# A change to a kernel

A Trainium2 kernel in raw Bass. Each change is traced through the code before it is run; then its result is given, and at the end why.

## The inputs

The reference program's inputs, by name, type and shape:

~~~text
x: float32 [6250, 96]
src: int32 [206250]
dst: int32 [206250]
edge_attr_32: float32 [206250, 32]
L0_gnn_W1_msg: float32 [96, 96]
L0_gnn_W1_edge: float32 [32, 96]
L0_gnn_W1_root: float32 [96, 96]
L0_gnn_b1: float32 [96]
L0_gnn_W2_msg: float32 [96, 96]
L0_gnn_W2_edge: float32 [32, 96]
L0_gnn_W2_root: float32 [96, 96]
L0_gnn_b2: float32 [96]
L1_gnn_W_self1: float32 [96, 96]
L1_gnn_W_neigh1: float32 [96, 96]
L1_gnn_b1: float32 [96]
L1_gnn_W_self2: float32 [96, 96]
L1_gnn_W_neigh2: float32 [96, 96]
L1_gnn_b2: float32 [96]
~~~

## The kernel

This version passes the check below. Parts that the changes do not touch are left out, as marked.

~~~python
import concourse.bass as bass
from concourse import mybir
from contextlib import ExitStack
N = 6250
D = 96
DA = 32
E = 206250
P = 128
CHUNK = P
CPG = 4
GROUP = CPG * CHUNK
GPI = 4
TURN = GPI * GROUP
TURNS = -(-E // TURN)
EP = TURNS * TURN
CHUNKS = EP // CHUNK
GROUPS = EP // GROUP
B = 10
H = B // 2
NT = -(-N // (B * P)) * B
NTURNS = NT // B
HALVES = NT // H
FULL = N // P
REST = N - FULL * P
HI = FULL + 1
PADN = NT * P - 1
ZROW = EP
BIG = 3.3895313892515355e38
EPS = 1e-5
CONVS = 4
MAXC = (0, 1)
WIN = 8
WCH = 4
WIN_CAP = WCH * CHUNK
KEYS = HI * WIN
WB = 7
NWIN = -(-N // WIN)
KB = GPI
KB_STEP = WB - KB
# ... lines 40 to 45 stand in the diff
               w_msg1, w_edge1, w_root1, b1, w_msg2, w_edge2, w_root2, b2,
               s_self1, s_neigh1, sb1, s_self2, s_neigh2, sb2, out):
    fp32 = mybir.dt.float32
    bf16 = mybir.dt.bfloat16
    fp16 = mybir.dt.float16
    i32 = mybir.dt.int32
# ... lines 52 to 54 left out
    ds = bass.ds
    table = nc.dram_tensor("table", (NT * P, D), fp32, kind="Internal").ap()
    scanned_rows = nc.dram_tensor("scanned_rows", (EP + 7, D), fp32, kind="Internal").ap()
    masks = nc.dram_tensor("masks", (2, EP), bf16, kind="Internal").ap()
    slabs = nc.dram_tensor("slabs", (NT, P, HI * P), bf16, kind="Internal").ap()
    ctx = ExitStack()
    with ctx:
        def sb(name, shape, dt=fp32, scope=ctx):
            return scope.enter_context(nc.sbuf_tensor(name, shape, dt))
        def sem(name):
            return ctx.enter_context(nc.semaphore(name))
        ident = sb("ident", [P, P])
# ... lines 67 to 70 left out
        epsc = sb("epsc", [P, 1])
        win_node = sb("win_node", [P, WB], i32)
        win_node_f = sb("win_node_f", [P, WB])
# ... lines 74 to 80 stand in the diff
        deg = sb("deg", [P, NT])
        inv_deg = sb("inv_deg", [P, NT])
        end_row = sb("end_row", [P, NT], i32)
        end_idx = sb("end_idx", [P, B], i32)
# ... lines 85 to 91 stand in the diff
        mv = sb("mv", [P, 2, H, 2])
        std = sb("std", [P, 2, H])
        rstd = sb("rstd", [P, 2, H])
        shift = sb("shift", [P, 2, H])
        featT = sb("featT", [D + 1, 2, H * P])
        msg = sb("msg", [P, B, D])
        row_i = row_first[:, :].bitcast(i32)
# ... lines 99 to 103 left out
        early = ExitStack()
        with early:
            bad = sb("bad", [P, 2], scope=early)
            bad_w = sb("bad_w", [P, WB], scope=early)
            bad_d = sb("bad_d", [P, HI], scope=early)
            krow = sb("krow", [P, KB, WCH, 2 * CHUNK], i32, early)
# ... lines 110 to 115 stand in the diff
                dst_i = sb("dst_i", [P, CHUNKS], i32, lists)
                line = sb("line", [P, CHUNKS], i32, lists)
                prev = sb("prev", [P, CHUNKS], i32, lists)
                hi_b = sb("hi_b", [P, CHUNKS], bf16, lists)
# ... lines 120 to 126 stand in the diff
        kept = hparts[1][:, :, :].bitcast(fp32)[:, :, 0:D]
        sparse = ExitStack()
        with sparse:
            idx = sb("idx", [P, GPI, CPG], i32, sparse)
            rows = sb("rows", [P, GPI, CPG, D], scope=sparse)
            attr = sb("attr", [P, GROUP], scope=sparse)
            mask = sb("mask", [D, GPI, GROUP], bf16, sparse)
            scan = sb("scan", [D, GPI, GROUP], scope=sparse)
            back = sb("back", [P, GPI, CPG * D], scope=sparse)
            hot_lo = sb("hot_lo", [P, GPI * CPG, P], bf16, sparse)
# ... lines 137 to 145 stand in the diff
        ps_back = [psum[:, j, :] for j in (2, 3)]
        ps_win = [psum[:, j, :] for j in (4, 5)]
        ps_deg = psum[:, 6, :]
        ps_cum = psum[:, 7, :]
        ps_turned = [psum[:, j:j + 2, :].rearrange("p a b -> p (a b)") for j in (0, 4)]
        ps_m = [psum[:, j, :] for j in (2, 3)]
        ps_r = [psum[:, j, :] for j in (6, 7)]
        weights_in = sem("weights_in")
        edges_in = sem("edges_in")
        nodes_in = sem("nodes_in")
        zeroed = sem("zeroed")
        masks_made = sem("masks_made")
        masks_stored = sem("masks_stored")
        pool_const = sem("pool_const")
        dve_step = sem("dve_step")
        pool_passed = sem("pool_passed")
        rows_in = sem("rows_in")
        dve_passed = sem("dve_passed")
        act_passed = sem("act_passed")
# ... lines 165 to 170 left out
        rows_known = sem("rows_known")
# ... lines 172 to 182 left out
        slab_stored = sem("slab_stored")
# ... lines 184 to 193 left out
        agg_in = [sem(f"agg_in{h}") for h in range(2)]
        feats_made = sem("feats_made")
        feats_turned = sem("feats_turned")
# ... lines 197 to 203 stand in the diff
        norm_made = sem("norm_made")
        resid_made = sem("resid_made")
        part2_made = sem("part2_made")
        parts_made = sem("parts_made")
        agg_used = sem("agg_used")
        nexts_in = sem("nexts_in")
        lines_in = sem("lines_in")
        slab_in = [sem(f"slab_in{j}") for j in range(SLABS)]
        dense_made = sem("dense_made")
        dense_used = sem("dense_used")
# ... lines 214 to 220 stand in the diff
            return i * GPI + (c * GROUPS + g)
        def win_no(i, c, w):
            return i * GPI + (c * CSLABS * 4 * GPI + w)
        @block.sync
        def _(sp):
            def store_table(c):
                with sp.Fori(0, NTURNS) as i:
                    for h in range(2):
                        sp.wait_ge(prods_taken, half_no(i, c, h) + 3)
                        sp.dma_start(
                            table[ds(i * (B * P) + h * H * P, H * P), :].rearrange("(t p) d -> p t d", p=P),
                            msg[:, h * H:(h + 1) * H, :]).then_inc(table_stored[h], 16)
            def edge_loads(c):
                with sp.Fori(0, TURNS) as i:
                    for g in range(GPI):
                        if g == 0 and c in MAXC:
                            sp.wait_ge(msgs_made, group_no(i, c, GPI))
                            sp.dma_start(attr[:, :], attr_t[ds(i * P, P), :]).then_inc(attr_in, 16)
# ... lines 239 to 267 stand in the diff
            sp.dma_start(row_at[0:P - 1, 1, :], row_at[1:P, 0, :]).then_inc(nexts_in, 16)
            sp.dma_start(row_at[P - 1:P, 1, 0:WB - 1], row_at[0:1, 0, 1:WB]).then_inc(nexts_in, 16)
            store_table(0)
            sp.wait_ge(masks_made, 1)
            sp.dma_start(masks[0, :].rearrange("(p c) -> p c", p=P), mask_max[:, :]).then_inc(masks_stored, 16)
            sp.dma_start(masks[1, :].rearrange("(p c) -> p c", p=P), mask_sum[:, :]).then_inc(masks_stored, 16)
            sp.wait_ge(masks_stored, 32)
            edge_loads(0)
            store_table(1)
            edge_loads(1)
            sp.wait_ge(ok_known, 1)
# ... lines 279 to 287 stand in the diff
                    edge_loads(c)
        @block.gpsimd
        def _(pool):
            def gather_edges(c):
                pool.wait_ge(table_stored[0], 16 * NTURNS * (c + 1) + 16)
                pool.wait_ge(table_stored[1], 16 * NTURNS * (c + 1) + 16)
# ... lines 294 to 325 left out
            def split_messages():
                with pool.Fori(0, NTURNS) as i:
                    for h in range(2):
# ... lines 329 to 331 left out
                        pool.wait_ge(prods_taken, half_no(i, 3, h) + 3)
                        pool.sem_inc(pool_passed, 1)
                        pool.tensor_tensor(m, m, part[0], ALU.subtract).then_inc(resid_made, 1)
                        pool.wait_ge(resid_made, n + (NTURNS + 1))
                        pool.wait_ge(part2_made, n + (NTURNS + 1))
                        pool.sem_inc(pool_passed, 1)
                        pool.tensor_tensor(part[2], m, part[1], ALU.subtract).then_inc(parts_made, 1)
# ... lines 339 to 345 stand in the diff
            pool.memset(zrow[:, :], 0.0)
            pool.memset(w_edge[0][:, :, :], 0.0)
            pool.memset(w_edge[1][:, :, :], 0.0)
# ... lines 349 to 351 left out
            pool.memset(ident[:, :], 0.0).then_inc(pool_const, 1)
            pool.wait_ge(pool_const, 1)
            pool.affine_select(out=ident[:, :], in_=ident[:, :], compare_op=ALU.not_equal, fill=1.0,
                               base=0, pattern=[[-1, P]], channel_multiplier=1)
# ... lines 356 to 362 stand in the diff
            gather_keys(1)
            gather_ends(0)
            pool.wait_ge(rows_known, 2)
            pool.affine_select(out=bad_w[:, :], in_=bad_w[:, :], compare_op=ALU.is_ge, fill=0.0,
                               base=NWIN - 1, pattern=[[-P, WB]], channel_multiplier=-1).then_inc(rows_known, 1)
# ... lines 368 to 376 left out
                    gather_ends(c)
        @block.scalar
        def _(act):
# ... lines 380 to 388 stand in the diff
                th = ds(i * B + h * H, H)
                m = ps_m[h][:, 0:H * D].rearrange("p (t d) -> p t d", d=D)
                slot = msg[:, h * H:(h + 1) * H, :]
                act.wait_ge(prods_made, n + 3)
                if form == "stored":
                    act.wait_ge(table_stored[h], (i + p * NTURNS) * 16 + 16)
                    nc.scalar.copy(slot, m).then_inc(prods_taken, 1)
                if form == "kept":
                    act.sem_inc(act_passed, 1)
                    nc.scalar.copy(kept[:, th, :], m)
                    nc.scalar.copy(hparts[0][:, th, 0:D], m).then_inc(prods_taken, 1)
                if form == "split":
                    act.wait_ge(parts_made, half_no(i, 0, h) + (NTURNS - 1))
# ... lines 402 to 412 stand in the diff
            def normalize(i, p, h):
                act.wait_ge(norm_made, half_no(i, p // 2, h) + 1)
                act.wait_ge(feats_turned, half_no(i, p, h) + 1)
# ... lines 416 to 422 stand in the diff
                def step(turned, normed, taken):
                    if normed and p in (0, 2):
                        deviation(normed[0], p, normed[1])
                    copy_turned(turned[0], p, turned[1], ps_turned[turned[1]])
                    if normed and p in (0, 2):
                        normalize(normed[0], p, normed[1])
                    if taken:
                        copy_products(taken[0], p, taken[1], form)
                if p in (0, 2):
                    deviation(0, p, 0)
                    normalize(0, p, 0)
                step((0, 0), (0, 1), None)
                with act.Fori(0, NTURNS - 1) as i:
                    step((i, 1), (i + 1, 0), (i, 0))
                    step((i + 1, 0), (i + 1, 1), (i, 1))
                step((NTURNS - 1, 1), None, (NTURNS - 1, 0))
                copy_products(NTURNS - 1, p, 1, form)
            def split_kept():
                with act.Fori(0, NTURNS) as i:
# ... lines 442 to 452 stand in the diff
                        act.wait_ge(out_made, i * 2 + (h + 1))
                        act.dma_start(out[ds(i * (B * P) + h * H * P, H * P), :].rearrange("(t p) d -> p t d", p=P),
                                      xs[:, ds(i * B + h * H, H), :]).then_inc(out_stored, 16)
                last = (NTURNS - 1) * B
                act.wait_ge(out_made, HALVES - 1)
                act.dma_start(out[last * P:(last + H) * P, :].rearrange("(t p) d -> p t d", p=P),
                              xs[:, last:last + H, :]).then_inc(out_stored, 16)
                act.wait_ge(out_made, HALVES)
# ... lines 461 to 501 left out
            def copy_keys(c, b):
                act.wait_ge(keys_turned, c * KB + b + 1)
                for o, bank in ((keyT, 0), (loT, 1)):
                    last = nc.scalar.copy(
                        o[:, b * P * WCH:(b + 1) * P * WCH].rearrange("p (w r) -> p r w", r=WCH),
                        ps_win[bank].rearrange("p (r w) -> p r w", r=WCH))
                last.then_inc(keys_copied, 1)
# ... lines 509 to 528 stand in the diff
        def _(pe):
            def turn_half(i, p, h, banks, lag):
                n = half_no(i, p, h)
# ... lines 532 to 591 stand in the diff
                    bank = ps_msg[g % 2][0:D, :]
                    pe.wait_ge(scan_done, n + 3)
                    if c in MAXC:
# ... lines 595 to 598 left out
                    for k in range(CPG):
                        o = bank[:, k * CHUNK:(k + 1) * CHUNK]
                        if c in MAXC:
                            last = nc.tensor.matmul(o, rows[:, g, k, :], ident[:, :], start=False, stop=k == CPG - 1)
                        else:
                            last = nc.tensor.transpose(o, rows[:, g, k, :], ident[:, :])
# ... lines 605 to 647 left out
            def turn_keys(c, b):
# ... lines 649 to 652 left out
                for bank, k in ((0, k_key), (1, k_lo)):
                    for r in range(WCH):
                        last = nc.tensor.transpose(ps_win[bank][:, r * P:(r + 1) * P], k[:, r, :], ident[:, :])
                last.then_inc(keys_turned, 1)
            pe.sem_inc(msgs_made, GPI)
# ... lines 658 to 670 stand in the diff
            pe.wait_ge(deg_copied, 1)
            nc.tensor.matmul(ps_cum[:, 0:NT], tri[:, :], deg[:, :], start=True, stop=True)
# ... lines 673 to 679 stand in the diff
            ok = pe.value_load(ok_i[0:1, 0:1])
# ... lines 681 to 688 stand in the diff
            with pe.Else():
                for c in (2, 3):
                    node_pass(c)
                    edge_loop(c)
        @block.vector
        def _(dve):
            steps = [0]
            def link(ins):
                ins.then_inc(dve_step, 1)
                steps[0] += 1
                dve.wait_ge(dve_step, steps[0])
            def bcast(v):
                return v.rearrange("p (t a) -> p t a", a=1).to_broadcast([P, H, D])
            def turns(per):
                base = steps[0]
                with dve.Fori(0, NTURNS) as i:
                    seen = [0]
                    def hop(ins):
                        ins.then_inc(dve_step, 1)
                        seen[0] += 1
                        dve.wait_ge(dve_step, i * (2 * per) + (base + seen[0]))
                    yield i, hop
                    assert seen[0] == 2 * per, seen[0]
                steps[0] = base + 2 * per * NTURNS
# ... lines 713 to 718 left out
            def sums(i, p, h, hop, dense):
                hb = slice(h * H, (h + 1) * H)
                th = ds(i * B + h * H, H)
                dve.wait_ge(roots_made, half_no(i, p, h) - (HALVES - 3))
                if dense:
                    add_parts(i, p, h)
                    dve.wait_ge(dense_used, i * B + ((p - 3) * NT + h * H + H + 2))
                else:
                    dve.wait_ge(agg_in[h], (i + (p - 1) * NTURNS + 1) * (16 * H))
                if p in (3, 4):
                    hop(nc.vector.tensor_tensor(cent[:, :, :], agg[:, hb, :], bcast(inv_deg[:, th]), ALU.mult))
                    hop(nc.vector.tensor_tensor(tmp[:, :, :], cent[:, :, :], root[:, th, :], ALU.add))
                else:
                    hop(nc.vector.tensor_tensor(tmp[:, :, :], agg[:, hb, :], root[:, th, :], ALU.add))
                if not dense:
                    dve.sem_inc(agg_used, 1)
            def norm(i, p, h, hop):
                k = half_no(i, p // 2, h)
                dve.sem_inc(dve_passed, 1)
                for s in range(H):
                    last = nc.vector.bn_stats(stats[:, s, :], xs[:, ds(i * B + (h * H + s), 1), :].rearrange("p t d -> p (t d)"))
                hop(last)
                dve.sem_inc(dve_passed, 1)
                for s in range(H):
                    last = nc.vector.bn_aggr(mv[:, h, s, :], stats[:, s, :])
                last.then_inc(var_made, 1)
                dve.wait_ge(std_made, k + 1)
                hop(nc.vector.reciprocal(rstd[:, h, :], std[:, h, :]))
# ... lines 747 to 759 stand in the diff
                            nc.vector.scalar_tensor_tensor(f, tmp[:, :, :], 0.01, tmp[:, :, :], ALU.mult, ALU.max).then_inc(feats_made, 1)
                        if p == 3:
                            nc.vector.tensor_scalar(f, tmp[:, :, :], 0.0, None, ALU.max).then_inc(feats_made, 1)
                        if p in (1, 3):
                            dve.wait_ge(feats_made, half_no(i, p, h) + 1)
# ... lines 765 to 771 stand in the diff
            def split_kept():
                part = [hparts[0][:, :, j * D:(j + 1) * D] for j in range(PARTS)]
                with dve.Fori(0, NTURNS) as i:
                    t = ds(i * B, B)
                    dve.wait_ge(prods_taken, half_no(i, 2, 1) + 3)
                    nc.vector.tensor_tensor(kept[:, t, :], kept[:, t, :], part[0][:, t, :], ALU.subtract).then_inc(resid_made, 1)
# ... lines 778 to 782 left out
            def edge_turn(i, c, quarter=None, with_keys=False):
                if c == 0:
# ... lines 785 to 790 left out
                    nc.vector.tensor_tensor(
# ... lines 792 to 794 left out
                        ALU.is_equal).then_inc(hot_made, 1)
                for g in range(GPI):
                    n = group_no(i, c, g)
                    if quarter is not None:
                        v = i - 1
                        dve.wait_ge(wins_made, win_no(v, c, g) + 1)
                        for r in range(WCH):
# ... lines 802 to 808 stand in the diff
                    dve.wait_ge(msgs_made, n + GPI + 1)
                    dve.wait_ge(back_made, n + 1)
                    dve.wait_ge(scan_done, n + GPI)
                    nc.vector.tensor_tensor_scan(
                        scan[:, g, :], mask[:, g, :], ps_msg[g % 2][0:D, :], scan[:, (g - 1) % GPI, GROUP - 1:GROUP],
                        ALU.add if c in MAXC else ALU.mult,
                        ALU.max if c in MAXC else ALU.add).then_inc(scan_done, 1)
# ... lines 816 to 822 left out
            def edge_loop_slabs(c):
                edge_turn(0, c, with_keys=True)
                with dve.Fori(0, CSLABS) as j:
                    for quarter in range(4):
# ... lines 827 to 849 stand in the diff
            dve.sem_inc(agg_used, 2)
            dve.sem_inc(back_copied, 2)
            dve.sem_inc(prods_taken, 2)
# ... lines 853 to 874 stand in the diff
            nc.vector.tensor_scalar(mask_sum[:, :], line[:, :].bitcast(fp32), -1.0, 1.0, ALU.mult, ALU.add).then_inc(masks_made, 1)
            dve.wait_ge(masks_made, 1)
            dve.wait_ge(edges_in, 32)
            link(nc.vector.tensor_scalar(prev[:, :], dst_i[:, :], 7, None, ALU.logical_shift_right))
            nc.vector.tensor_copy(hi_b[:, :], prev[:, :])
            link(nc.vector.tensor_scalar(line[:, :], dst_i[:, :], P - 1, None, ALU.bitwise_and))
            link(nc.vector.tensor_copy(lo_b[:, :], line[:, :]))
# ... lines 882 to 965 left out
~~~

## The check

Each version is built for the chip and then run in the instruction-level simulator with its race detector on. The run must end, and the outputs must be finite and agree with the reference within bounds. A version can fail by a data race, a semaphore race, a deadlock, NaN or inf, wrong values, a read of memory that it has not written, or a refusal by the build. The simulator fills memory that was never written with NaN and refuses most reads of bytes that still belong to an earlier tile.

## Change 1, to the kernel above

~~~diff
--- before.py
+++ after.py
@@ -40,6 +40,7 @@
 CSLABS = NT // 2
 DEG_CAP = 256
 SLABS = 5
+FREE_SLABS = 3
 PARTS = 3
 EROWS = CHUNKS + WCH
 def gnn_kernel(nc: bass.Bass, x, src_t, dst_t, dst_line, edges_packed, attr_t,
@@ -74,7 +75,7 @@
         row_first = sb("row_first", [P, CHUNKS])
         w_cat = [sb(f"w_cat{c}", [D + 1, 2 * D]) for c in range(CONVS)]
         w_edge = [sb(f"w_edge{c}", [P, GPI, D]) for c in MAXC]
-        iota_k = sb("iota_k", [P, KEYS], fp16)
+        iota_k = sb("iota_k", [P, KEYS + 1], fp16)
         src_i = sb("src_i", [P, CHUNKS + GPI * CPG], i32)
         xs = sb("xs", [P, NT, D])
         root = sb("root", [P, NT, D])
@@ -85,7 +86,7 @@
         row_at = sb("row_at", [P, 2, WB])
         row_idx = sb("row_idx", [P, WB, WCH], i32)
         agg = sb("agg", [P, B, D])
-        feat = sb("feat", [P, B, D])
+        feat = sb("feat", [P, B, D + 1])
         tmp = sb("tmp", [P, H, D])
         cent = sb("cent", [P, H, D])
         stats = sb("stats", [P, H, 6])
@@ -110,6 +111,7 @@
             k_loc = sb("k_loc", [P, WCH, CHUNK], i32, early)
             k_a = sb("k_a", [P, WCH, CHUNK], i32, early)
             k_key = sb("k_key", [P, WCH, CHUNK], scope=early)
+            k_s = sb("k_s", [P, WCH, CHUNK], i32, early)
             k_lo = sb("k_lo", [P, WCH, CHUNK], scope=early)
             lists = ExitStack()
             with lists:
@@ -120,7 +122,7 @@
                 lo_b = sb("lo_b", [P, CHUNKS], bf16, lists)
                 mask_max = sb("mask_max", [P, CHUNKS], bf16, lists)
                 mask_sum = sb("mask_sum", [P, CHUNKS], bf16, lists)
-                iota_i = k_loc[:, :, :].rearrange("p r e -> p (r e)")[:, 0:KEYS]
+                iota_i = k_loc[:, :, :].rearrange("p r e -> p (r e)")[:, 0:KEYS + 1]
                 iota_b = sb("iota_b", [P, P], bf16, lists)
                 row_flag = prev[:, :].bitcast(fp32)
         hparts = [sb(f"hparts{j}", [P, NT, PARTS * D], bf16) for j in range(2)]
@@ -137,9 +139,12 @@
             hot_hi = sb("hot_hi", [P, GPI * CPG, NT], bf16, sparse)
             win_lo = sb("win_lo", [P, 2, WCH, P], bf16, sparse)
             win_key = sb("win_key", [P, 2, WCH, KEYS], bf16, sparse)
-            new_slab = sb("new_slab", [P, HI, P], bf16, sparse)
-            keyT = sb("keyT", [P, KB * P * WCH], scope=sparse)
-            loT = sb("loT", [P, KB * P * WCH], scope=sparse)
+            windows = ExitStack()
+            with windows:
+                new_slab = sb("new_slab", [P, HI, P], bf16, windows)
+                keyT = sb("keyT", [P, KB * P * WCH], scope=windows)
+                loT = sb("loT", [P, KB * P * WCH], scope=windows)
+            featT_all = sb("featT_all", [D + 1, NT, P], scope=sparse)
         slab = sb("slab", [P, SLABS, HI, P], bf16)
         psum = ctx.enter_context(nc.psum_tensor("psum", [P, 8, GROUP], fp32))
         ps_msg = [psum[:, j, :] for j in (0, 1)]
@@ -197,7 +202,9 @@
         featT_copied = sem("featT_copied")
         prods_made = sem("prods_made")
         prods_taken = sem("prods_taken")
+        root_prods_made = sem("root_prods_made")
         roots_made = sem("roots_made")
+        first_weights_in = sem("first_weights_in")
         table_stored = [sem(f"table_stored{h}") for h in range(2)]
         var_made = sem("var_made")
         std_made = sem("std_made")
@@ -214,7 +221,7 @@
         out_made = sem("out_made")
         out_stored = sem("out_stored")
         block = ctx.enter_context(nc.Block())
-        W_DMAS = 3 * CONVS + GPI * len(MAXC)
+        W_DMAS = 3 * (CONVS - 1) + GPI * len(MAXC)
         def half_no(i, p, h):
             return i * 2 + (p * HALVES + h)
         def group_no(i, c, g):
@@ -239,29 +246,29 @@
                         sp.wait_ge(scan_done, group_no(i, c, g + 1))
                         m = masks[0 if c in MAXC else 1, ds(i * TURN + g * GROUP, GROUP)]
                         sp.dma_start(mask[:, g, :], m.rearrange("(a e) -> a e", a=1).to_broadcast([D, GROUP])).then_inc(mask_in[g], 16)
-            def slab_loads(c):
-                with sp.Fori(0, NTURNS) as i:
-                    for s in range(B):
-                        t = i * B + ((c - 2) * NT + s)
-                        sp.wait_ge(dense_made, t + 1)
-                        sp.dma_start(slab[:, s % SLABS].rearrange("p k d -> p (k d)"),
-                                     slabs[ds(i * B + s, 1), :, :].rearrange("a p n -> p (a n)")).then_inc(slab_in[s % SLABS], 16)
+            def slab_load(i, c, s):
+                t = i * B + ((c - 2) * NT + s)
+                sp.wait_ge(dense_made, t + 1)
+                sp.dma_start(slab[:, s % SLABS].rearrange("p k d -> p (k d)"),
+                             slabs[ds(i * B + s, 1), :, :].rearrange("a p n -> p (a n)")).then_inc(slab_in[s % SLABS], 16)
+            def weight_loads(c, wm, wr, b, landed):
+                sp.dma_start(w_cat[c][0:D, 0:D], wm).then_inc(landed, 16)
+                sp.dma_start(w_cat[c][0:D, D:2 * D], wr).then_inc(landed, 16)
+                sp.dma_start(w_cat[c][D:D + 1, D:2 * D], b.rearrange("(a d) -> a d", a=1)).then_inc(landed, 16)
             sp.wait_ge(zeroed, 1)
-            sp.dma_start(row_i, dst_t[0:1, :].to_broadcast([P, CHUNKS])).then_inc(rows_in, 16)
             sp.dma_start(xs[:, 0:FULL, :], x[0:FULL * P, :].rearrange("(t p) d -> p t d", p=P)).then_inc(nodes_in, 16)
             sp.dma_start(xs[0:REST, FULL, :], x[FULL * P:N, :]).then_inc(nodes_in, 16)
-            for c, (wm, wr, b) in enumerate([(w_msg1, w_root1, b1), (w_msg2, w_root2, b2),
-                                             (s_neigh1, s_self1, sb1), (s_neigh2, s_self2, sb2)]):
-                sp.dma_start(w_cat[c][0:D, 0:D], wm).then_inc(weights_in, 16)
-                sp.dma_start(w_cat[c][0:D, D:2 * D], wr).then_inc(weights_in, 16)
-                sp.dma_start(w_cat[c][D:D + 1, D:2 * D], b.rearrange("(a d) -> a d", a=1)).then_inc(weights_in, 16)
+            sp.dma_start(row_i, dst_t[0:1, :].to_broadcast([P, CHUNKS])).then_inc(rows_in, 16)
+            weight_loads(0, w_msg1, w_root1, b1, first_weights_in)
+            sp.dma_start(src_i[:, 0:CHUNKS], src_t).then_inc(edges_in, 16)
+            sp.dma_start(dst_i[:, :], dst_t).then_inc(edges_in, 16)
+            for c, (wm, wr, b) in enumerate([(w_msg2, w_root2, b2), (s_neigh1, s_self1, sb1), (s_neigh2, s_self2, sb2)]):
+                weight_loads(c + 1, wm, wr, b, weights_in)
             for c, we in enumerate([w_edge1, w_edge2]):
                 for g in range(GPI):
                     sp.dma_start(w_edge[c][DA * g:DA * g + DA, g, :], we).then_inc(weights_in, 16)
             for j, stored in enumerate(back_stored + table_stored + [slab_stored]):
                 sp.dma_start(scanned_rows[ZROW + j:ZROW + j + 1, :], zrow[0:1, :]).then_inc(stored, 16)
-            sp.dma_start(src_i[:, 0:CHUNKS], src_t).then_inc(edges_in, 16)
-            sp.dma_start(dst_i[:, :], dst_t).then_inc(edges_in, 16)
             sp.wait_ge(rows_known, 1)
             sp.dma_start(line[:, :], dst_line[1:1 + EP].rearrange("(p c) -> p c", p=P)).then_inc(lines_in, 16)
             sp.dma_start(prev[:, :], dst_line[0:EP].rearrange("(p c) -> p c", p=P)).then_inc(lines_in, 16)
@@ -279,9 +286,16 @@
             ok = sp.value_load(ok_i[0:1, 0:1])
             with sp.If(ok):
                 sp.wait_ge(slab_stored, 16 * (NT + 1))
-                sp.wait_ge(feats_made, 2 * HALVES + 1)
-                slab_loads(2)
-                slab_loads(3)
+                sp.wait_ge(feats_made, 3 * HALVES - 2)
+                for s in range(FREE_SLABS):
+                    slab_load(0, 2, s)
+                sp.wait_ge(roots_made, 3 * HALVES + 2)
+                for s in range(FREE_SLABS, B):
+                    slab_load(0, 2, s)
+                for c, begin in ((2, 1), (3, 0)):
+                    with sp.Fori(begin, NTURNS) as i:
+                        for s in range(B):
+                            slab_load(i, c, s)
             with sp.Else():
                 for c in (2, 3):
                     store_table(c)
@@ -339,7 +353,7 @@
             pool.memset(xs[:, FULL:NT, :], 0.0)
             for c in range(CONVS):
                 pool.memset(w_cat[c][:, :], 0.0)
-            pool.memset(featT[:, :, :], 1.0)
+            pool.memset(feat[:, :, :], 1.0)
             pool.memset(row_at[:, :, :], 0.0)
             pool.memset(epsc[:, :], EPS)
             pool.memset(src_i[:, CHUNKS:], 0)
@@ -356,7 +370,7 @@
             pool.affine_select(out=tri[:, :], in_=ones[:, :], compare_op=ALU.is_ge, fill=0.0,
                                base=0, pattern=[[1, P]], channel_multiplier=-1)
             pool.iota(win_node[:, :], pattern=[[P * WIN, WB]], base=0, channel_multiplier=WIN)
-            pool.iota(iota_i, pattern=[[1, KEYS]], base=0, channel_multiplier=0).then_inc(pool_const, 1)
+            pool.iota(iota_i, pattern=[[1, KEYS + 1]], base=0, channel_multiplier=0).then_inc(pool_const, 1)
             pool.wait_ge(rows_known, 1)
             gather_keys(0)
             gather_edges(0)
@@ -380,9 +394,18 @@
             def copy_turned(i, p, h, banks):
                 n = half_no(i, p, h)
                 act.wait_ge(feats_turned, n + 3)
-                act.wait_ge(prods_made, n + 1)
+                act.sem_inc(act_passed, 1)
+                t = i * B + h * H
+                nc.scalar.copy(featT_all[:, ds(t, H - 1), :],
+                               banks[0:D + 1, 0:GROUP].rearrange("p (t n) -> p t n", n=P))
+                nc.scalar.copy(featT_all[:, ds(t + (H - 1), 1), :],
+                               banks[0:D + 1, GROUP:H * P].rearrange("p (t n) -> p t n", n=P)).then_inc(featT_copied, 1)
+            def copy_turned_dense(i, p, h, banks):
+                n = half_no(i, p, h)
+                act.wait_ge(feats_turned, n + 3)
+                act.wait_ge(root_prods_made, n + 1)
                 for o in (slice(0, GROUP), slice(GROUP, H * P)):
-                    last = nc.scalar.copy(featT[0:D, h, o], banks[0:D, o])
+                    last = nc.scalar.copy(featT[:, h, o], banks[0:D + 1, o])
                 last.then_inc(featT_copied, 1)
             def copy_products(i, p, h, form):
                 n = half_no(i, p, h)
@@ -402,11 +425,15 @@
                     act.sem_inc(act_passed, 1)
                     nc.scalar.copy(hparts[1][:, th, 0:D], m)
                     nc.scalar.copy(slot, m).then_inc(prods_taken, 1)
-                nc.scalar.copy(root[:, th, :], ps_r[h][:, 0:H * D].rearrange("p (t d) -> p t d", d=D)).then_inc(roots_made, 1)
-                if form == "split":
-                    act.wait_ge(resid_made, half_no(i, 0, h) + (NTURNS + 1))
-                    act.sem_inc(act_passed, 1)
-                    nc.scalar.copy(hparts[1][:, th, D:2 * D], slot).then_inc(part2_made, 1)
+            def copy_root(i, p, h):
+                act.wait_ge(root_prods_made, half_no(i, p, h) + 3)
+                act.sem_inc(act_passed, 1)
+                nc.scalar.copy(root[:, ds(i * B + h * H, H), :],
+                               ps_r[h][:, 0:H * D].rearrange("p (t d) -> p t d", d=D)).then_inc(roots_made, 1)
+            def copy_roots(p):
+                with act.Fori(0, NTURNS) as i:
+                    for h in range(2):
+                        copy_root(i, p, h)
             def deviation(i, p, h):
                 act.wait_ge(var_made, half_no(i, p // 2, h) + 1)
                 nc.scalar.activation(std[:, h, :], mv[:, h, :, 1], ACT.Sqrt, bias=epsc[:, 0:1]).then_inc(std_made, 1)
@@ -416,7 +443,7 @@
                 act.sem_inc(act_passed, 1)
                 for s in range(H):
                     last = nc.scalar.activation(
-                        feat[:, h * H + s, :], xs[:, ds(i * B + (h * H + s), 1), :].rearrange("p t d -> p (t d)"),
+                        feat[:, h * H + s, 0:D], xs[:, ds(i * B + (h * H + s), 1), :].rearrange("p t d -> p (t d)"),
                         ACT.Relu, bias=shift[:, h, s:s + 1], scale=rstd[:, h, s:s + 1])
                 last.then_inc(feats_made, 1)
             def node_pass(p, form):
@@ -442,11 +469,18 @@
                     act.wait_ge(resid_made, i + 1)
                     act.sem_inc(act_passed, 1)
                     nc.scalar.copy(hparts[0][:, ds(i * B, B), D:2 * D], kept[:, ds(i * B, B), :]).then_inc(part2_made, 1)
+                    for h in range(2):
+                        copy_root(i, 2, h)
             def dense_pass(p):
                 with act.Fori(0, NTURNS) as i:
                     for h in range(2):
-                        copy_turned(i, p, h, ps_turned[0])
+                        copy_turned_dense(i, p, h, ps_turned[0])
                         copy_products(i, p, h, "split")
+                        copy_root(i, p, h)
+                        act.wait_ge(resid_made, half_no(i, 0, h) + (NTURNS + 1))
+                        act.sem_inc(act_passed, 1)
+                        nc.scalar.copy(hparts[1][:, ds(i * B + h * H, H), D:2 * D],
+                                       msg[:, h * H:(h + 1) * H, :]).then_inc(part2_made, 1)
             def store_result():
                 with act.Fori(0, NTURNS - 1) as i:
                     for h in range(2):
@@ -509,20 +543,26 @@
             act.wait_ge(edges_in, 32)
             first_indices(0)
             node_pass(0, "stored")
+            copy_roots(0)
             edge_loop_slabs(0)
             first_indices(1)
+            act.wait_ge(slab_stored, (CSLABS + 1) * 16)
             node_pass(1, "stored")
+            copy_roots(1)
             edge_loop_slabs(1)
             act.wait_ge(ok_known, 1)
             ok = act.value_load(ok_i[0:1, 0:1])
             with act.If(ok):
+                act.wait_ge(slab_stored, (NT + 1) * 16)
                 node_pass(2, "kept")
                 split_kept()
                 dense_pass(3)
             with act.Else():
+                act.wait_ge(slab_stored, (NT + 1) * 16)
                 for c in (2, 3):
                     first_indices(c)
                     node_pass(c, "stored")
+                    copy_roots(c)
                     edge_loop(c)
             store_result()
         @block.tensor
@@ -532,60 +572,71 @@
                 pe.wait_ge(feats_made, n + 1)
                 pe.wait_ge(featT_copied, n + (3 - lag))
                 for s in range(H):
-                    last = nc.tensor.transpose(banks[0:D, s * P:(s + 1) * P], feat[:, h * H + s, :], ident[:, :])
+                    last = nc.tensor.transpose(banks[0:D + 1, s * P:(s + 1) * P], feat[:, h * H + s, :], ident[:, :])
                 last.then_inc(feats_turned, 1)
-            def multiply_half(i, p, h):
+            def multiply_half(i, p, h, turned, name, free, made):
                 n = half_no(i, p, h)
+                ps, w = (ps_m, w_cat[p][:, 0:D]) if name == "msg" else (ps_r, w_cat[p][:, D:2 * D])
                 pe.wait_ge(featT_copied, n + 3)
-                pe.wait_ge(prods_taken, n + 1)
-                pe.wait_ge(roots_made, n + 1)
+                pe.wait_ge(free, n + 1)
                 for s in range(H):
-                    nc.tensor.matmul(ps_m[h][:, s * D:(s + 1) * D], featT[:, h, s * P:(s + 1) * P], w_cat[p][:, 0:D],
-                                     start=True, stop=True)
-                    last = nc.tensor.matmul(ps_r[h][:, s * D:(s + 1) * D], featT[:, h, s * P:(s + 1) * P],
-                                            w_cat[p][:, D:2 * D], start=True, stop=True)
-                last.then_inc(prods_made, 1)
-            def dense_tile(i, q, s, first=False):
+                    last = nc.tensor.matmul(ps[h][:, s * D:(s + 1) * D], turned(i, h, s), w, start=True, stop=True)
+                last.then_inc(made, 1)
+            def messages_half(i, h, p, turned=None):
+                multiply_half(i, p, h, turned or in_all, "msg", prods_taken, prods_made)
+            def root_half(i, h, p, turned=None):
+                multiply_half(i, p, h, turned or in_all, "root", roots_made, root_prods_made)
+            def in_all(i, h, s):
+                return featT_all[:, i * B + h * H + s, :]
+            def in_ring(i, h, s):
+                return featT[:, h, s * P:(s + 1) * P]
+            def dense_tile(i, q, s, first=False, begin=0, end=HI):
                 t = i * B + (q * NT + s)
-                pe.wait_ge(slab_in[s % SLABS], (i * (B // SLABS) + (q * (NT // SLABS) + s // SLABS + 1)) * 16)
-                pe.wait_ge(dense_used, t + 1)
-                for k in range(HI):
+                if begin == 0:
+                    pe.wait_ge(slab_in[s % SLABS], (i * (B // SLABS) + (q * (NT // SLABS) + s // SLABS + 1)) * 16)
+                    pe.wait_ge(dense_used, t + 1)
+                for k in range(begin, end):
                     if first and q == 0 and k % B == 0:
                         pe.wait_ge(parts_made, k // B + 1)
-                    if first and q == 1 and k in (0, NT - H):
-                        pe.wait_ge(parts_made, NTURNS + HALVES - (k == 0))
+                    if first and q == 1 and k in (0, NT - B, NT - H):
+                        pe.wait_ge(parts_made, NTURNS + HALVES - {0: 2, NT - B: 1, NT - H: 0}[k])
                     last = nc.tensor.matmul(ps_win[s % 2][:, 0:PARTS * D], slab[:, s % SLABS, k, :],
                                             hparts[q][:, k, :], start=k == 0, stop=k == HI - 1)
-                last.then_inc(dense_made, 1)
+                if end == HI:
+                    last.then_inc(dense_made, 1)
             def node_pass(p):
                 def turn(i, h):
                     turn_half(i, p, h, ps_turned[h], 2)
+                halves = [(i, h) for i in range(NTURNS) for h in range(2)]
                 turn(0, 0)
-                with pe.Fori(0, NTURNS - 1) as i:
-                    turn(i, 1)
-                    multiply_half(i, p, 0)
-                    turn(i + 1, 0)
-                    multiply_half(i, p, 1)
-                turn(NTURNS - 1, 1)
-                for h in range(2):
-                    multiply_half(NTURNS - 1, p, h)
-            def dense_half(i, q, h, first=False):
-                for s in range(h * H, (h + 1) * H):
-                    dense_tile(i, q, s, first and s == 0)
+                for behind, half in zip(halves, halves[1:]):
+                    turn(*half)
+                    messages_half(*behind, p)
+                messages_half(*halves[-1], p)
+                for half in halves:
+                    root_half(*half, p)
+                pe.wait_ge(roots_made, (p + 1) * HALVES + 2)
+            def dense_half(i, q, h, begin=0):
+                for s in range(h * H + begin, (h + 1) * H):
+                    dense_tile(i, q, s)
             def dense_pass(p):
                 q = p - 3
                 def node_half(i, h):
                     turn_half(i, p, h, ps_turned[0], 1)
-                    multiply_half(i, p, h)
-                dense_half(0, q, 0, True)
+                    messages_half(i, h, p, in_ring)
+                    root_half(i, h, p, in_ring)
+                dense_tile(0, q, 0, True)
+                dense_half(0, q, 0, 1)
                 with pe.Fori(0, NTURNS - 1) as i:
                     dense_half(i, q, 1)
                     node_half(i, 0)
                     dense_half(i + 1, q, 0)
                     node_half(i, 1)
                 dense_half(NTURNS - 1, q, 1)
-                for h in range(2):
-                    node_half(NTURNS - 1, h)
+                node_half(NTURNS - 1, 0)
+                dense_tile(0, q + 1, 0, True, 0, NT - B)
+                node_half(NTURNS - 1, 1)
+                dense_tile(0, q + 1, 0, True, NT - B, HI)
             def edge_turn(i, c, quarter=None, with_keys=False):
                 def gather_in(g):
                     n = group_no(i, c, g)
@@ -658,13 +709,14 @@
             pe.sem_inc(back_made, GPI)
             pe.sem_inc(feats_turned, 2)
             pe.sem_inc(prods_made, 2)
+            pe.sem_inc(root_prods_made, 2)
             pe.sem_inc(hot_used, 1)
             pe.sem_inc(wins_made, 2)
             pe.sem_inc(dense_made, SLABS)
-            pe.wait_ge(weights_in, 16 * W_DMAS)
+            pe.wait_ge(first_weights_in, 16 * 3)
             pe.wait_ge(pool_const, 2)
             node_pass(0)
-            pe.wait_ge(roots_made, HALVES + 2)
+            pe.wait_ge(weights_in, 16 * W_DMAS)
             nc.tensor.matmul(ps_deg[:, 0:NT], zbf[:, :], zbf[:, 0:NT], start=True, stop=False)
             edge_loop_slabs(0)
             nc.tensor.matmul(ps_deg[:, 0:NT], zbf[:, :], zbf[:, 0:NT], start=False, stop=True).then_inc(deg_made, 1)
@@ -673,7 +725,6 @@
             nc.tensor.matmul(ps_cum[:, NT:2 * NT], ones[:, :], deg[:, :], start=True, stop=True).then_inc(cum_made, 1)
             node_pass(1)
             pe.wait_ge(bad_made, 1)
-            pe.wait_ge(roots_made, 2 * HALVES + 2)
             nc.tensor.matmul(ps_cum[0:1, 0:1], ones[:, 0:1], bad[:, 0:1], start=True, stop=True).then_inc(bad_summed, 1)
             edge_loop_slabs(1)
             pe.wait_ge(ok_known, 1)
@@ -681,8 +732,8 @@
             with pe.If(ok):
                 node_pass(2)
                 dense_pass(3)
-                for h in range(2):
-                    dense_half(0, 1, h, True)
+                dense_half(0, 1, 0, 1)
+                dense_half(0, 1, 1)
                 with pe.Fori(1, NTURNS) as i:
                     for h in range(2):
                         dense_half(i, 1, h)
@@ -747,13 +798,12 @@
                 nc.vector.scalar_tensor_tensor(shift[:, h, :], mv[:, h, :, 0], -1.0, rstd[:, h, :],
                                                ALU.mult, ALU.mult).then_inc(norm_made, 1)
             def node_pass(p, dense):
-                for i, hop in turns({0: 2, 1: 1, 2: 5, 3: 2, 4: 2}[p]):
+                for i, hop in turns({1: 1, 2: 5, 3: 2, 4: 2}[p]):
                     for h in range(2):
                         th = ds(i * B + h * H, H)
-                        f = feat[:, h * H:(h + 1) * H, :]
+                        f = feat[:, h * H:(h + 1) * H, 0:D]
                         xt = xs[:, th, :]
-                        if p > 0:
-                            sums(i, p, h, hop, dense)
+                        sums(i, p, h, hop, dense)
                         if p in (1, 3):
                             dve.wait_ge(feats_turned, half_no(i, p, h) + 1)
                         if p == 1:
@@ -765,7 +815,6 @@
                         if p == 2:
                             hop(nc.vector.scalar_tensor_tensor(tmp[:, :, :], tmp[:, :, :], 0.01, tmp[:, :, :], ALU.mult, ALU.max))
                             hop(nc.vector.tensor_tensor(xt, xt, tmp[:, :, :], ALU.add))
-                        if p in (0, 2):
                             norm(i, p, h, hop)
                         if p == 4:
                             nc.vector.tensor_tensor(xt, xt, tmp[:, :, :], ALU.add).then_inc(out_made, 1)
@@ -802,7 +851,7 @@
                             col = v * (GPI * WCH) + (g * WCH + r + c * (CSLABS * 4 * GPI - KB_STEP * P) * WCH)
                             nc.vector.tensor_scalar(win_lo[:, g % 2, r, :], iota_k[:, 0:P], loT[:, ds(col, 1)],
                                                     None, ALU.is_equal)
-                            last = nc.vector.tensor_scalar(win_key[:, g % 2, r, :], iota_k[:, :],
+                            last = nc.vector.tensor_scalar(win_key[:, g % 2, r, :], iota_k[:, 1:],
                                                            keyT[:, ds(col, 1)], None, ALU.is_equal)
                         last.then_inc(wins_hot, 1)
                     dve.wait_ge(mask_in[g], (i + c * TURNS + 1) * 16)
@@ -827,23 +876,19 @@
                         edge_turn(j * 4 + (quarter + 1), c, quarter)
             def keys(c, b):
                 u = c * KB + b
-                w = c * KB_STEP + b
                 s_part, d_part = krow[:, b, :, 0:CHUNK], krow[:, b, :, CHUNK:2 * CHUNK]
+                first = win_node[:, c * KB_STEP + b:c * KB_STEP + b + 1]
                 dve.wait_ge(krow_in[b], 16 * WCH * (c + 1))
                 if u >= 1:
                     dve.wait_ge(keys_turned, u)
-                link(nc.vector.tensor_tensor(k_loc[:, :, :], d_part,
-                                             win_node[:, w:w + 1].rearrange("p (a c) -> p a c", a=1).to_broadcast([P, WCH, CHUNK]),
-                                             ALU.subtract))
+                nc.vector.tensor_tensor(k_loc[:, :, :], d_part,
+                                        first.rearrange("p (a c) -> p a c", a=1).to_broadcast([P, WCH, CHUNK]), ALU.subtract)
+                link(nc.vector.tensor_scalar(k_s[:, :, :], s_part, 7, 3, ALU.logical_shift_right, ALU.logical_shift_left))
                 link(nc.vector.tensor_scalar(k_a[:, :, :], k_loc[:, :, :], -WIN, None, ALU.bitwise_and))
-                link(nc.vector.tensor_scalar(k_lo[:, :, :], k_a[:, :, :], 0.0, None, ALU.is_equal))
-                link(nc.vector.tensor_scalar(k_a[:, :, :], s_part, 7, 3, ALU.logical_shift_right, ALU.logical_shift_left))
-                link(nc.vector.tensor_tensor(k_key[:, :, :], k_a[:, :, :], k_loc[:, :, :], ALU.add))
-                link(nc.vector.scalar_tensor_tensor(k_key[:, :, :], k_key[:, :, :], 1.0, k_lo[:, :, :], ALU.add, ALU.mult))
-                link(nc.vector.tensor_scalar(k_key[:, :, :], k_key[:, :, :], -1.0, None, ALU.add))
-                link(nc.vector.tensor_scalar(k_a[:, :, :], s_part, P - 1, None, ALU.bitwise_and))
+                link(nc.vector.scalar_tensor_tensor(k_key[:, :, :], k_s[:, :, :], 1.0, k_loc[:, :, :], ALU.add, ALU.add))
+                nc.vector.scalar_tensor_tensor(k_key[:, :, :], k_a[:, :, :], 0.0, k_key[:, :, :], ALU.is_equal, ALU.mult)
+                link(nc.vector.scalar_tensor_tensor(k_lo[:, :, :], k_s[:, :, :], -float(P // WIN), s_part, ALU.mult, ALU.add))
                 dve.sem_inc(krow_used, 1)
-                link(nc.vector.tensor_copy(k_lo[:, :, :], k_a[:, :, :]))
                 dve.sem_inc(keys_made, 1)
             dve.sem_inc(scan_done, GPI)
             dve.sem_inc(featT_copied, 2)
@@ -853,22 +898,25 @@
             dve.sem_inc(roots_made, 2)
             dve.sem_inc(wins_copied, 2)
             dve.sem_inc(dense_used, 2)
-            dve.wait_ge(rows_in, 16)
+            dve.wait_ge(nodes_in, 32)
             dve.wait_ge(pool_const, 2)
             link(nc.vector.tensor_copy(win_node_f[:, :], win_node[:, :]))
-            link(nc.vector.tensor_copy(row_flag, row_i))
-            link(nc.vector.tensor_copy(row_first[:, :], row_flag))
-            for b in range(WB):
-                link(nc.vector.tensor_scalar(row_flag, row_first[:, :], win_node_f[:, b:b + 1], 0.0, ALU.is_lt, ALU.add,
-                                             accum_out=row_at[:, 0, b:b + 1]))
-            link(nc.vector.tensor_scalar(row_at[:, 0, :], row_at[:, 0, :], -1.0, 0.0, ALU.add, ALU.max))
-            for r in range(WCH):
-                link(nc.vector.tensor_scalar(row_idx[:, :, r], row_at[:, 0, :], float(r), None, ALU.add))
-            dve.sem_inc(rows_known, 1)
-            dve.wait_ge(nodes_in, 32)
-            dve.wait_ge(weights_in, 16 * W_DMAS)
-            dve.wait_ge(pool_const, 2)
-            node_pass(0, False)
+            for t in range(NTURNS):
+                for h in range(2):
+                    norm(t, 0, h, link)
+                    b = 2 * t + h - 1
+                    if b == 0:
+                        dve.wait_ge(rows_in, 16)
+                        link(nc.vector.tensor_copy(row_flag, row_i))
+                        link(nc.vector.tensor_copy(row_first[:, :], row_flag))
+                    if 0 <= b < WB:
+                        link(nc.vector.tensor_scalar(row_flag, row_first[:, :], win_node_f[:, b:b + 1], 0.0, ALU.is_lt, ALU.add,
+                                                     accum_out=row_at[:, 0, b:b + 1]))
+                    if b == WB:
+                        link(nc.vector.tensor_scalar(row_at[:, 0, :], row_at[:, 0, :], -1.0, 0.0, ALU.add, ALU.max))
+                        for r in range(WCH):
+                            link(nc.vector.tensor_scalar(row_idx[:, :, r], row_at[:, 0, :], float(r), None, ALU.add))
+                        dve.sem_inc(rows_known, 1)
             dve.wait_ge(lines_in, 32)
             link(nc.vector.tensor_tensor(line[:, :].bitcast(fp32), line[:, :], prev[:, :], ALU.not_equal))
             nc.vector.tensor_scalar(mask_max[:, :], line[:, :].bitcast(fp32), -BIG, None, ALU.mult)
~~~

### Trace

1. Hunks in order.
 - Constants: FREE_SLABS=3.
 - SBUF: iota_k gains a column, feat gains a ones column, `k_s` joins `early`, iota_i gains an element. new_slab, keyT and loT move into `windows`, and featT_all follows at their address.
 - Semaphores: root_prods_made, first_weights_in, W_DMAS.
 - SP: reordered input loads and staged slab loads.
 - Pool: ones in feat, longer iota.
 - ACT: copy_turned goes to featT_all, with a separate dense version, copy_root and slab_stored waits.
 - PE: 97-row transposes, messages before roots, dense_tile split by k.
 - DVE: pass 0 unrolled with the row search in it, shorter keys().

2. Numbers: NT=50, NTURNS=5, HALVES=10, HI=49, KEYS=392, CHUNKS=1616, CSLABS=25, P=128.

3. Does featT_all collide with live data? Offsets in `sparse`: idx 64, rows 6144, attr 2048, mask 4096, scan 8192, back 6144, hot_lo 4096, hot_hi 1600, win_lo 2048, win_key 6272. These total 40704 bytes. featT_all takes 50*128*4=25600, so 40704..66304. A slab slot is 49*128*2=12544 bytes, and three end at 37632, below 40704. Slots 3 and 4 wait for `roots_made >= 3*HALVES+2` = 32, which is 2 initial plus 30 root copies, and each root copy follows its root matmuls. The early slots wait for feats_made 28, a pass-2 value, reached only after edge loop 1 has been summed. FREE_SLABS=3 fits.

4. The other alias is featT_all over new_slab, keyT and loT. Before pass 1 ACT waits `(CSLABS+1)*16` = 416, which is 25 stores plus the zero row, so new_slab has been read out. Before pass 2 it waits 51*16. copy_roots(c) waits for all root products before later copies fill keyT, so featT_all is no longer read. This alias closes.

5. What does `k_s` do to the layout? It adds 4*128*4 = 2048 bytes inside `early`, whose space is handed on to hparts and, past that, to `sparse`. Offsets from the start of `early`, all its allocations being printed:
 - bad 8, bad_w 28, bad_d 196: 232.
 - krow 4*4*256*4 = 16384: 16616.
 - k_loc, k_a, k_key, k_lo, 2048 each: 24808. With k_s: 26856.
 - dst_i, line, prev, 6464 each: 46248.
 - hi_b 49480, lo_b 52712, mask_max 55944, mask_sum 59176, iota_b 59432.
 
 The two hparts take 2*50*288*2 = 57600 bytes from that same start, and sparse begins at 57600. Before the change the lists ended at 57384, 216 bytes inside hparts. Now they end at 59432, 1832 bytes inside sparse. Rounding of the three small tensors to 32 bytes moves this by only 56 bytes.

6. Which tensors meet there? idx covers 57600..57664 and rows starts at 57664. Before that rounding, mask_sum is 55944..59176, so its tail lies on idx and on rows slot g=0 (57664..59200). iota_b, 59176..59432 before rounding, reaches into slot 1. The scoped reuse is real: slab depends on the same reuse of sparse.

7. Is the overlap ordered by existing waits? DVE writes mask_sum with `nc.vector.tensor_scalar(mask_sum[:, :], ...).then_inc(masks_made, 1)` after lines_in, and SP reads it by `sp.dma_start(masks[1, :]...)`. SP issues `store_table(0)` before that DMA. The pool's gather_edges(0) visibly waits only for `table_stored` at 16*NTURNS+16 = 96 per half, which store_table(0) supplies. Nothing there waits for masks_stored, so gathered rows can land in slot g=0 while the mask_sum DMA is reading, or before it. The Trainium skill's DMA page says that DMAs are ordered only by a completion semaphore, so separate queues give no help.

8. Is idx affected too? ACT runs `first_indices(0)` after `edges_in >= 32`, before node_pass(0). DVE writes mask_sum much later and no printed wait connects it to the use of idx. The bodies of first_indices and the remaining gather lines are left out, but the printed waits are chosen for tensors that used to be disjoint. iota_b sits in `lists` beside lo_b and hi_b. Those feed the c==0 hot comparison, whose operands are partly left out, and rows is refilled each turn of that loop.

9. Other hunks, briefly.
 - feat's column 96 is set to 1.0 by the pool and activations write only 0:D, so the transpose carries ones to row 96. 97 partitions are legal, and two 512-fp32 banks hold 640 columns, with ACT copying 512 and 128 separately.
 - iota_i needs 393 of k_loc's 512 elements. fp16 holds 392 exactly.
 - keys(): k_s=(s>>7)*8, and s-16*k_s = s&127. k_key = (k_s+1+k_loc) times the in-window flag is compared with 1..392. A zero matches nothing, as intended.
 - parts_made: k=0 waits 13 = 5+8, k=40 waits 14, k=45 waits 15. The split tile uses bank 4 while node_half uses 0-3, 6 and 7, so no bank is shared.
 - Weights: first_weights_in 48, and W_DMAS = 9+8 = 17 matches the loads issued.
 - roots: in pass 2 PE waits roots_made 32 after its root halves. ACT delivers these in split_kept once DVE has made the residuals, which need only prods_taken. No cycle.

10. Weighing: the featT_all aliasing, the dense split and the semaphore counts hold up. The fault is the 2048-byte k_s, which pushes mask_sum and iota_b past hparts onto idx and rows. These have independent writers and readers on DVE, ACT, SP DMA and pool DMA. Wrong gathers or masks could follow, but a race detector should meet the unordered accesses first. The forecast is a data race.

Verdict before the run: it fails with a data race (chance of passing: 9 in 100).

### Result

The version deadlocked.

~~~text
DeadlockException: Deadlock detected!
simulate(): machine quiescent with 9 timeline(s) still parked — deadlock:
  Core 0: ACT waits for SP, SP waits for PL, PL waits for DVE, DVE waits for ACT.
  The program has branches, so an instruction said to be still to come may never run.
  Core 0: ACT is stuck at I-1565 (TensorCopy, kernel.py:418): table_stored0 (Sem163) is 16 and must be >= 32. SP I-106 (DMACopy, kernel.py:237) would add 16, but comes 8 instructions after I-86, where SP is stuck; 3 more instructions would add to it.
  Core 0: SP is stuck at I-86 (DMACopy, kernel.py:273): rows_known (Sem118) is 0 and must be >= 1. PL I-894 (TensorScalarAffineSelect, kernel.py:380) would add 1, but comes 143 instructions after I-647, where PL is stuck; 2 more instructions would add to it.
  Core 0: PL is stuck at I-647 (RegisterMove, just before kernel.py:337): rows_known (Sem118) is 0 and must be >= 1. DVE I-8658 (EventSemaphore, just before kernel.py:790) would add 1, but comes 52 instructions after I-8588, where DVE is stuck; 2 more instructions would add to it.
  Core 0: DVE is stuck at I-8588 (Reciprocal, kernel.py:797): std_made (Sem166) is 5 and must be >= 6. ACT I-1482 (Activation, kernel.py:439) adds 1 on each pass of its loop, and ACT is stuck in that loop at I-1565; 9 more instructions would add to it.
  Core 0: P
~~~

## Trying a fix

ACT holds at table_stored0 16 of 32, so it cannot refill msg before SP stores turn 0. SP waits for rows_known 1 ahead of store_table(0); PL waits for it too. The unrolled DVE loop, which set this off, raises rows_known at `b == WB`, after norm 8, but norm 5 needs std_made 6 from ACT. The message is cut after `P`. The repair must let SP store during the norms: store_table(0) goes before the rows_known wait, keeping the interleaved search. Hidden behind it, as steps 5 to 8 found, the 2048 bytes of `k_s` carry mask_sum and iota_b past 57600 onto idx and rows. `k_s` is last read by the instruction that writes k_lo elementwise, so an int32 view of k_lo can replace it and restore the layout.

~~~diff
--- before.py
+++ after.py
@@ -112,6 +112,6 @@
             k_a = sb("k_a", [P, WCH, CHUNK], i32, early)
             k_key = sb("k_key", [P, WCH, CHUNK], scope=early)
-            k_s = sb("k_s", [P, WCH, CHUNK], i32, early)
             k_lo = sb("k_lo", [P, WCH, CHUNK], scope=early)
+            k_s = k_lo[:, :, :].bitcast(i32)
             lists = ExitStack()
             with lists:
@@ -270,4 +270,5 @@
             for j, stored in enumerate(back_stored + table_stored + [slab_stored]):
                 sp.dma_start(scanned_rows[ZROW + j:ZROW + j + 1, :], zrow[0:1, :]).then_inc(stored, 16)
+            store_table(0)
             sp.wait_ge(rows_known, 1)
             sp.dma_start(line[:, :], dst_line[1:1 + EP].rearrange("(p c) -> p c", p=P)).then_inc(lines_in, 16)
@@ -275,5 +276,4 @@
             sp.dma_start(row_at[0:P - 1, 1, :], row_at[1:P, 0, :]).then_inc(nexts_in, 16)
             sp.dma_start(row_at[P - 1:P, 1, 0:WB - 1], row_at[0:1, 0, 1:WB]).then_inc(nexts_in, 16)
-            store_table(0)
             sp.wait_ge(masks_made, 1)
             sp.dma_start(masks[0, :].rearrange("(p c) -> p c", p=P), mask_max[:, :]).then_inc(masks_stored, 16)
~~~

SP's stores now need only prods_taken, which PE and ACT supply without rows_known, so all ten norms and the row search can finish; the lines and masks follow. With `k_s` inside k_lo the lists end below 57600 again. The wait on keys_turned already precedes every write to k_lo, and the last operation reads and writes the same elements in place. The remaining risk is a later race or count in the pass 2 and dense hunks, with their new aliases; these recount cleanly, so passing is likelier than not. Chance of passing: 77 in 100.

The patched version passed the check.

The run confirms that the program ends with right values and no reported race; the patched version was not run on a chip. The move of `store_table(0)`, the last two hunks of the patch, cures the cycle without undoing the interleaved search. The loads of `line` and `prev` and the `row_at` copies now follow the last store of pass 0. The first block of keys has no wait on `keys_turned` ahead of its write to `k_lo`, and needs none, since nothing has read `k_lo` by then. The `k_s` edit was not tested alone, so its need rests on the layout arithmetic.

## Why change 1 failed

A queue runs in order, so a store that frees a buffer of a running pass must not stand behind a wait that the same pass satisfies only at a point it cannot reach without that store. The rule comes from the waits of the program itself. Before the change DVE finished the row search ahead of `node_pass(0, False)` with no need of ACT, which made the order on SP safe.

For the layout, a scope's space goes to the next tensors from its start, so an early scope may outgrow only into a tenant that stays idle while the scope's data on those bytes is live, with each hand-over of the bytes ordered, as by a wait. Before the change the lists ended inside `hparts`, which pass 2 is the first to use.

A chip would hang as well (not run): the Trainium skill's page on debugging hangs lists unsatisfiable semaphore waits as a cause.

The trace in hindsight. Step 7 stopped short. Its line "SP issues `store_table(0)` before that DMA" is true, but it does not ask what SP waits for before `store_table(0)`. Step 9 declared "No cycle" for pass 2 only, and no step traced the DVE hunk that moves `rows_known` into pass 0. Running ACT's loop into its second trip against the count that the zero row alone gives would have shown the stop. Step 10 then said that the semaphore counts hold up and named `k_s` as the fault, so it forecast a data race where the run deadlocked.

Step 7 also credits all 96 to `store_table(0)`; the stores give 80 and the zero row 16.

The overlap of steps 5 to 8 has sound arithmetic, given stack allocation: 59432 against 57600. It is likely a real second fault, but the deadlock came first, and the gather body is left out. The patched version lacks it, since `k_s` is a view of `k_lo` and the lists end at 57384 again by the trace's count; no run had the cycle cured and the overlap left in.

To carry over. When a semaphore increment moves from before a software-pipelined pass into that pass, list every queue that waits on it. Then check whether work queued behind such a wait frees a buffer that the pass needs before it can reach the increment.
